# Order of the constant set-up on GpSimd, and the constant count that TensorE waits for before its warm-up

A Trainium2 kernel in raw Bass, reviewed for correctness before it was run.

## The reference

~~~python
import numpy as np
import jax
import jax.numpy as jnp
def _softmax(x, axis=-1):
    return jax.nn.softmax(x, axis=axis)
def _gelu(x):
    return jax.nn.gelu(x, approximate=True)
def _silu(x):
    return jax.nn.silu(x)
def _sigmoid(x):
    return jax.nn.sigmoid(x)
def _layernorm(x, axis=-1, eps=1e-05):
    m = jnp.mean(x, axis=axis, keepdims=True)
    v = jnp.var(x, axis=axis, keepdims=True)
    return (x - m) / jnp.sqrt(v + eps)
def _scatter_add(tgt, idx, src, axis=0):
    return tgt.at[idx].add(src)
def _segment_sum(src, seg, n):
    return jax.ops.segment_sum(src, seg, n)
kernel_name = 'mk_macaron_d1_jaxref_r8_f149ac'
def setup_inputs(seed: int=0):
    np.random.seed(seed)
    _w = jnp.asarray
    def _L0_attn_setup():
        import jax, jax.numpy as jnp
        import numpy as np
        H = 512
        D = H // 4
        key = jax.random.key(seed)
        k1, k2, k3, k4, k5 = jax.random.split(key, 5)
        x = jax.random.normal(k1, (4, 512, H), dtype=jnp.float32)
        s_in = 1.0 / np.sqrt(H)
        Wqkv = jax.random.normal(k2, (H, 3 * D), dtype=jnp.float32) * s_in
        bqkv = jax.random.normal(k3, (3 * D,), dtype=jnp.float32) * 0.01
        Wo = jax.random.normal(k4, (D, H), dtype=jnp.float32) * (1.0 / np.sqrt(D))
        bo = jax.random.normal(k5, (H,), dtype=jnp.float32) * 0.01
        return {'x': x, 'Wqkv': Wqkv, 'bqkv': bqkv, 'Wo': Wo, 'bo': bo}
    _L0_attn_in = _L0_attn_setup()
    def _L0_ffn_setup():
        import jax, jax.numpy as jnp
        import numpy as np
        TOP_K = 2
        key = jax.random.key(seed)
        k0, k1, k2 = jax.random.split(key, 3)
        B, S, D, H, E = (4, 256, 512, 512, 8)
        sc = 1.0 / np.sqrt(D).astype(np.float32)
        x = jax.random.normal(k0, (B, S, D), dtype=jnp.float32)
        W_gate = jax.random.normal(k1, (D, E), dtype=jnp.float32) * sc
        b_gate = jnp.zeros((E,), dtype=jnp.float32)
        W_e = jax.random.normal(k2, (E, D, H), dtype=jnp.float32) * sc
        b_e = jnp.zeros((E, H), dtype=jnp.float32)
        return {'x': x, 'W_gate': W_gate, 'b_gate': b_gate, 'W_e': W_e, 'b_e': b_e}
    _L0_ffn_in = _L0_ffn_setup()
    _d = {'L0_attn_x': _L0_attn_in['x'], 'L0_attn_Wqkv': _L0_attn_in['Wqkv'], 'L0_attn_bqkv': _L0_attn_in['bqkv'], 'L0_attn_Wo': _L0_attn_in['Wo'], 'L0_attn_bo': _L0_attn_in['bo'], 'L0_ffn_W_gate': _L0_ffn_in['W_gate'], 'L0_ffn_b_gate': _L0_ffn_in['b_gate'], 'L0_ffn_W_e': _L0_ffn_in['W_e'], 'L0_ffn_b_e': _L0_ffn_in['b_e']}
    _x0 = _d['L0_attn_x']
    _d['L0_attn_x'] = jax.random.normal(jax.random.fold_in(jax.random.key(seed), 1), (4, 256, 512), dtype=_x0.dtype)
    del _x0
    return _d
def reference(L0_attn_x, L0_attn_Wqkv, L0_attn_bqkv, L0_attn_Wo, L0_attn_bo, L0_ffn_W_gate, L0_ffn_b_gate, L0_ffn_W_e, L0_ffn_b_e):
    def _L0_attn_ref(x, Wqkv, bqkv, Wo, bo):
        import jax, jax.numpy as jnp
        import numpy as np
        H = 512
        D = H // 4
        B, S, C = x.shape
        d = C // 4
        qkv = jnp.einsum('bsc,cf->bsf', x, Wqkv) + bqkv
        qkv = qkv.reshape(B, S, 3, d)
        q, k, v = (qkv[:, :, 0], qkv[:, :, 1], qkv[:, :, 2])
        scale = 1.0 / jnp.sqrt(jnp.float32(d)).astype(x.dtype)
        attn = jnp.einsum('bqd,bkd->bqk', q, k) * scale
        attn = jax.nn.softmax(attn, axis=-1)
        out = jnp.einsum('bqk,bkd->bqd', attn, v)
        return jnp.einsum('bqd,dc->bqc', out, Wo) + bo
    def _L0_ffn_ref(x, W_gate, b_gate, W_e, b_e):
        import jax, jax.numpy as jnp
        import numpy as np
        TOP_K = 2
        logits = x @ W_gate + b_gate
        _, top_idx = jax.lax.top_k(logits, TOP_K)
        y_all = jax.nn.relu(jnp.einsum('bsd,edh->bseh', x, W_e) + b_e)
        y = jnp.take_along_axis(y_all, top_idx[..., None], axis=2)
        return y.mean(axis=2)
    x = L0_attn_x
    x = x + 0.5 * _L0_ffn_ref(_layernorm(x, axis=-1), L0_ffn_W_gate, L0_ffn_b_gate, L0_ffn_W_e, L0_ffn_b_e)
    x = x + _L0_attn_ref(_layernorm(x, axis=-1), L0_attn_Wqkv, L0_attn_bqkv, L0_attn_Wo, L0_attn_bo)
    x = x + 0.5 * _L0_ffn_ref(_layernorm(x, axis=-1), L0_ffn_W_gate, L0_ffn_b_gate, L0_ffn_W_e, L0_ffn_b_e)
    return x
_drawn_inputs = setup_inputs
def setup_inputs(seed=0):
    import zlib
    import numpy as np
    out = dict(_drawn_inputs(seed))
    spreads = {'L0_ffn_b_gate': (0.0, 0.1), 'L0_ffn_b_e': (0.0, 0.1)}
    factors = {'L0_attn_bqkv': 2.964, 'L0_attn_bo': 4.171}
    for name, (base, spread) in spreads.items():
        noise = np.random.default_rng([zlib.crc32(name.encode()), seed]).standard_normal(out[name].shape)
        drawn = base * np.exp(spread * noise) if base else spread * noise
        out[name] = jnp.asarray(drawn.astype(out[name].dtype))
    for name, factor in factors.items():
        out[name] = (out[name] * factor).astype(out[name].dtype)
    return out
~~~

## The kernel before

This version passed the check below.

Parts that the change does not touch are left out, as marked.

~~~python
from contextlib import ExitStack
import concourse.bass as bass
from concourse import mybir
P = 128
ALU = mybir.AluOpType
ACT = mybir.ActivationFunctionType
F32 = mybir.dt.float32
F32R = mybir.dt.float32r
BF16 = mybir.dt.bfloat16
I32 = mybir.dt.int32
U32 = mybir.dt.uint32
AX_X = mybir.AxisListType.X
EPS = 1e-5
TOP_K = 2
def macaron_kernel(nc, x_in, w_qkv, b_qkv, w_o, b_o, w_gate, b_gate, w_e, b_e, out):
    B, S, H = x_in.shape
    E, _, HO = w_e.shape
    D = w_o.shape[0]
    T = B * S
    NT = T // P
    NC = H // P
    TB = S // P
    J = NT * TOP_K
    JB = TB * TOP_K
    NS = T * TOP_K // P + E - 1
    WE = NC * H
    SCALE = float(D) ** -0.5
    HALF_MEAN = 0.5 / TOP_K
    NO_PAIR = 2 * TOP_K * T
# ... lines 30 to 33 left out
    with ExitStack() as ctx:
        def sb(name, shape, dt=F32, at=ctx):
            return at.enter_context(nc.sbuf_tensor(name, shape, dt))
        def psum(name, shape):
            return ctx.enter_context(nc.psum_tensor(name, shape, F32))
        def sem(name):
            return ctx.enter_context(nc.semaphore(name))
        xn_dram = [nc.dram_tensor(f"xn_dram{f}", [T, H], F32, kind="Internal") for f in range(2)]
        z_dram = [nc.dram_tensor(f"z_dram{f}", [TOP_K * T, H], F32, kind="Internal") for f in range(2)]
        XN = 4
        XG = 3
        YB = 3
        ZB = 2
        MR = 8
# ... lines 48 to 72 left out
        ident = sb("ident", [P, P])
        before = sb("before", [P, P], BF16)
        ones = sb("ones", [P, P], BF16)
        iota_e = sb("iota_e", [P, E])
        iota_r = sb("iota_r", [P, P], BF16)
        iota_t = sb("iota_t", [P, NS])
        thresh = sb("thresh", [P, E, NT])
        part_id = sb("part_id", [P, 1])
        place_id = sb("place_id", [P, J])
        zeros_e = sb("zeros_e", [P, E])
        ntile = sb("ntile", [P, E])
        incl = sb("incl", [P, E])
        excl = sb("excl", [P, E])
        rank_f = sb("rank_f", [P, J])
        rank_u = sb("rank_u", [P, J], U32)
        slot_r = sb("slot_r", [P, J], U32)
        rank_t = sb("rank_t", [P, J], U32)
        start_t = sb("start_t", [P, J])
        slot_t = sb("slot_t", [P, J])
        place_lo = sb("place_lo", [P, NS])
        place = sb("place", [P, NS], U32)
        tok = sb("tok", [P, NS], U32)
        eid_f = sb("eid_f", [1, NS])
        eid = sb("eid", [1, NS], I32)
        slot_tiles = sb("slot_tiles", [1, YB, -(-NS // YB)])
        used = sb("used", [1, YB, -(-NS // YB)])
        sent_all = sb("sent_all", [1, YB])
        sent_f = sb("sent_f", [1, YB])
        sent = sb("sent", [1, YB], I32)
        nmax = sb("nmax", [P, TB])
        smax = sb("smax", [P, TB])
        psumrow = sb("psumrow", [P, TB])
        pinv = sb("pinv", [P, TB])
        with ExitStack() as shared:
            xn = sb("xn", [P, XN, H], at=shared)
            xt_gate = sb("xt_gate", [P, NC, S], at=shared)
            with ExitStack() as part:
                xn_more = sb("xn_more", [P, NT - XN, H], at=part)
                ones_row = sb("ones_row", [1, P], at=part)
                in_tile = sb("in_tile", [P, J, NS], at=part)
                mark = sb("mark", [P, 2, J, NS], BF16, at=part)
                above = sb("above", [P, E, NT], at=part)
                passed = sb("passed", [1, NS, E], at=part)
                row_hot = sb("row_hot", [P, J, P], BF16, at=part)
                picked = sb("picked", [P, NT, TOP_K, E], at=part)
            with ExitStack() as part:
                xt_att = sb("xt_att", [P, NC, S], at=part)
                qk = sb("qk", [P, 2, S], at=part)
                v_ring = [sb(f"v{i}", [P, TB, D], at=part) for i in range(2)]
                prob = sb("prob", [P, TB, S], at=part)
                pt = sb("pt", [P, TB, S], at=part)
                ot = prob[:, 0, :]
                z_rows = sb("z_rows", [P, ZB, TOP_K, H], at=part)
        with ExitStack() as shared:
            xg = sb("xg", [P, XG, H], at=shared)
            xt_hi = sb("xt_hi", [P, 2, H], F32R, at=shared)
            xt_lo = sb("xt_lo", [P, 2, H], F32R, at=shared)
            ypre = sb("ypre", [P, 2, H], at=shared)
            yrow = sb("yrow", [P, YB, H], at=shared)
        with ExitStack() as shared:
            z_last = sb("z_last", [P, NT - 2 - ZB, TOP_K, H], at=shared)
        def z_slot(f, i):
            if f == 0 or i < ZB:
                return z_rows[:, i % ZB, :, :]
            return z_mid[:, i - ZB, :, :] if i < ZB + 2 else z_last[:, i - ZB - 2, :, :]
        tp_ps = [psum(f"tp_ps{i}", [P, 512]) for i in range(2)]
        y0_ps = psum("y0_ps", [P, 512])
        qk_ps = psum("qk_ps", [P, 512])
        v_ps = psum("v_ps", [P, 512])
        sp_ps = psum("sp_ps", [P, 512])
        g_ps = psum("g_ps", [P, 512])
        rk_ps = psum("rk_ps", [P, 512])
        y_ps = [y0_ps, qk_ps]
        be_ps = [y0_ps, qk_ps, v_ps, sp_ps]
        gate_ps = g_ps[0:E, 0:S]
        logit_ps = g_ps[:, S:S + TB * E].rearrange("p (t e) -> p t e", e=E)
        rank = rk_ps[:, 0:(NT + 1) * E].rearrange("p (t e) -> p t e", e=E)
        list_ps = g_ps[:, 0:2 * NS].rearrange("p (a t) -> p a t", a=2)
        CONSTS = 12 + YB
        ATT_LOADS = 5
        x_in_sem = [sem(f"x_loaded{b}") for b in range(B)]
        gate_in = sem("gate_weights_loaded")
        be_in = sem("be_loaded")
        raw_in = [sem(f"raw_loaded{n}") for n in range(2 * E)]
        att_in = sem("attention_weights_loaded")
        const_made = sem("const_made")
        const_step = sem("const_step")
        be_done = sem("be_done")
        be_copied = sem("be_copied")
        be_copied_act = sem("be_copied_act")
        hi_made = sem("hi_made")
        lo_made_dve = sem("lo_made_dve")
        lo_made_pool = sem("lo_made_pool")
        dve_step = sem("dve_step")
        var_made = sem("var_made")
        rstd_made = sem("rstd_made")
        xn_made = sem("xn_made")
        xn_stored = [sem(f"xn_stored{s}") for s in range(NT)]
        tp_full = sem("tp_full")
        tp_copied = sem("tp_copied")
        gate_done = sem("gate_done")
        gate_copied = sem("gate_copied")
        logit_done = sem("logit_done")
        logit_read = sem("logit_read")
        onehot_made = sem("onehot_made")
        rank_done = sem("rank_done")
        rank_read = sem("rank_read")
        in_tile_made = sem("in_tile_made")
        mark_made = sem("mark_made")
        row_made = sem("row_made")
        row_hot_made = sem("row_hot_made")
        list_done = sem("list_done")
        tok_made = sem("tok_made")
        eid_made = sem("eid_made")
        sent_made = sem("sent_made")
        gathered = [sem(f"gathered{s}") for s in range(XG)]
        xt_made = sem("xt_made")
        exp_done = sem("exp_done")
        ypre_made = sem("ypre_made")
        yrow_made = sem("yrow_made")
        scattered = [sem(f"scattered{s}") for s in range(YB)]
        z_in = [[sem(f"z_loaded{f}_{s}") for s in range((ZB, NT)[f])] for f in range(2)]
        z_first = [[sem(f"z_first{i}_{k}") for k in range(TOP_K)] for i in range(TB)]
        z_summed = sem("z_summed")
        x_ffn = sem("x_ffn")
        bo_added = sem("bo_added")
        qk_done = sem("qk_done")
        qk_copied = sem("qk_copied")
        v_done = sem("v_done")
        v_made = sem("v_made")
        score_done = sem("score_done")
        nmax_made = sem("nmax_made")
        prob_made = sem("prob_made")
        pt_done = sem("pt_done")
        pt_copied = sem("pt_copied")
        ot_done = sem("ot_done")
        ot_copied = sem("ot_copied")
        wo_done = sem("wo_done")
        x_att = sem("x_att")
        out_stored = sem("out_stored")
        def of(kind, b):
            return [(kind, i) for i in range(TB * b, TB * (b + 1))]
        tp_uses = [u for b in range(B) for u in of("g0", b)] + [("exp0", t) for t in range(NS)]
        tp_uses += of("att", 0)
        norms = [u for b in range(B) for u in of("g0", b)] + of("att", 0) + of("att", 1)
        for b in range(B):
            tp_uses += (of("att", b + 1) if b + 1 < B else []) + (of("g1", b - 1) if b else [])
            norms += (of("g1", b - 1) if b else []) + (of("att", b + 2) if b + 2 < B else [])
        norms += of("g1", B - 1)
        tp_uses += of("g1", B - 1) + [("exp1", t) for t in range(NS)]
        use_no = {u: n for n, u in enumerate(tp_uses)}
        norm_no = {u: n for n, u in enumerate(norms)}
        def xn_slot(n):
            return n if n < NT else n % XN
# ... lines 227 to 233 left out
        SUM_END = [3, 5, 7]
        MARK_AT = 13
        WARM_SPLIT = 6
        WARM_ATT = 14
        WARM = [14, 10]
        AHEAD = 5
        DVE_HALVES = [1, 3, 5, 7, 12, 13, 14, 15]
        POOL_HALVES = [n for n in range(2 * E) if n not in DVE_HALVES]
        BE_ACT = [E - 2, E - 1]
        def half(w, n):
            return w[:, n * (WE // 2):(n + 1) * (WE // 2)]
        def split_lo(eng, n, done):
            eng.wait_ge(hi_made, n + 1)
            eng.tensor_tensor(half(wlo, n), half(raw, n), half(whi, n).bitcast(F32),
                              ALU.subtract).then_inc(done, 1)
        HEAD, STEP = 2, 6
        LOOPS = (NS - 1 - HEAD) // STEP
        REST = HEAD + LOOPS * STEP
        def slot_uses(ring, s):
            return sum(1 for t in range(NS) if t % ring == s)
        block = ctx.enter_context(nc.Block())
        @block.sync
        def _(sp):
            for b in range(B):
                sp.dma_start(x[:, TB * b:TB * (b + 1), :],
                             x_rows[b * S:(b + 1) * S, :].rearrange("(t p) h -> p t h", p=P)
                             ).then_inc(x_in_sem[b], 16)
            for n in range(2 * E):
                if n >= AHEAD:
                    sp.wait_ge(hi_made, n - AHEAD + 1)
                rows = w_e[n // 2].rearrange("(c p) h -> p c h", p=P)
                sp.dma_start(half(raw, n).rearrange("p (c h) -> p c h", h=H),
                             rows[:, NC // 2 * (n % 2):NC // 2 * (n % 2 + 1), :]
                             ).then_inc(raw_in[n], 16)
            sp.wait_ge(gathered[XG - 1], 16)
            sp.dma_start(wqkv[:], w_qkv.rearrange("(c p) n -> p c n", p=P)).then_inc(att_in, 16)
            sp.dma_start(wo[:], w_o).then_inc(att_in, 16)
            sp.dma_start(bqk[:], b_qkv[0:2 * D].rearrange("(j d) -> d j", j=2),
                         allow_slow_non_contiguous=True).then_inc(att_in, 16)
            sp.dma_start(bv_bc[:], b_qkv[2 * D:3 * D].partition_broadcast(P)).then_inc(att_in, 16)
            sp.dma_start(bo_bc[:], b_o.partition_broadcast(P)).then_inc(att_in, 16)
            def wait_scatters(f):
                sp.wait_ge(sent_made, f + 1)
                counts = [sp.value_load(sent[0:1, s:s + 1], min_val=16 * (T * TOP_K // P // YB),
                                        max_val=16 * 2 * NS) for s in range(YB)]
                for s in range(YB):
                    sp.wait_ge(scattered[s], counts[s])
            def load_z(f, i):
                ring = (ZB, NT)[f]
                if f == 0 and i >= ZB:
                    sp.wait_ge(x_ffn, i - ZB + 1)
                if f and i == ZB + 2:
                    sp.wait_ge(tp_full, len(tp_uses))
                if f and i == ZB + 3:
                    sp.wait_ge(exp_done, 2 * NS)
                    sp.wait_ge(yrow_made, 2 * NS)
                if f == 0 and i < TB:
                    for k in range(TOP_K):
                        sp.dma_start(z_slot(f, i)[:, k, :],
                                     z_dram[f].rearrange("(k t p) h -> k t p h", k=TOP_K, p=P)[k, i]
                                     ).then_inc(z_first[i][k], 16)
                    return
                sp.dma_start(z_slot(f, i),
                             z_dram[f].rearrange("(k t p) h -> t p k h", k=TOP_K, p=P)[i]
                             ).then_inc(z_in[f][i % ring], 16)
            for f in range(2):
                wait_scatters(f)
                for i in range(NT):
                    load_z(f, i)
            for i in range(NT):
                sp.wait_ge(x_ffn, NT + i + 1)
                sp.dma_start(out_rows[i * P:(i + 1) * P, :], x[:, i, :]).then_inc(out_stored, 16)
            for s in range(YB):
                sp.wait_ge(scattered[s], 16 * 2 * slot_uses(YB, s))
            sp.wait_ge(out_stored, 16 * NT)
        @block.gpsimd
        def _(pool):
            steps = [0]
            def link(ins):
                steps[0] += 1
                ins.then_inc(const_step, 1)
                pool.wait_ge(const_step, steps[0])
            pool.memset(ones_row[:], 1.0).then_inc(const_made, 1)
            link(pool.memset(ident[:], 0.0))
            pool.affine_select(out=ident[:], in_=ident[:], compare_op=ALU.not_equal, fill=1.0, base=0,
                               pattern=[[-1, P]], channel_multiplier=1).then_inc(const_made, 1)
            pool.memset(neg_half[:], -0.5).then_inc(const_made, 1)
            pool.iota(iota_e[:], pattern=[[1, E]], base=0, channel_multiplier=0,
                      allow_small_or_imprecise_dtypes=True).then_inc(const_made, 1)
            link(pool.memset(ones[:], 1.0))
            pool.affine_select(out=before[:], in_=ones[:], compare_op=ALU.is_gt, fill=0.0, base=0,
                               pattern=[[1, P]], channel_multiplier=-1).then_inc(const_made, 1)
            pool.iota(iota_r[:], pattern=[[1, P]], base=0, channel_multiplier=0,
                      allow_small_or_imprecise_dtypes=True).then_inc(const_made, 1)
            pool.iota(iota_t[:], pattern=[[1, NS]], base=0, channel_multiplier=0,
                      allow_small_or_imprecise_dtypes=True).then_inc(const_made, 1)
            pool.iota(thresh[:], pattern=[[0, E], [P, NT]], base=0, channel_multiplier=0,
                      allow_small_or_imprecise_dtypes=True).then_inc(const_made, 1)
            pool.iota(part_id[:], pattern=[[0, 1]], base=0, channel_multiplier=1,
                      allow_small_or_imprecise_dtypes=True).then_inc(const_made, 1)
            pool.iota(place_id[:].rearrange("p (t k) -> p t k", k=TOP_K), pattern=[[P, NT], [T, TOP_K]],
                      base=-NO_PAIR, channel_multiplier=0,
                      allow_small_or_imprecise_dtypes=True).then_inc(const_made, 1)
            pool.memset(zeros_e[:], 0.0).then_inc(const_made, 1)
            for s in range(YB):
                pool.memset(sent_all[:, s:s + 1], 16.0 * slot_uses(YB, s)).then_inc(const_made, 1)
            pool.iota(slot_tiles[:], pattern=[[1, YB], [YB, -(-NS // YB)]], base=0, channel_multiplier=0,
                      allow_small_or_imprecise_dtypes=True).then_inc(const_made, 1)
            def deviations(kind, b):
                n = norm_no[(kind, TB * b)]
                s = n % MR
                pool.wait_ge(var_made, n // TB + 1)
                if n >= MR:
                    pool.wait_ge(xn_made, n - MR + TB)
                pool.tensor_tensor(rstd[:, s:s + TB], var_eps[:, s:s + TB], neg_half[:], ALU.pow
                                   ).then_inc(rstd_made, 1)
            def gather(f, t):
                if t >= XG:
                    pool.wait_ge(tp_full, use_no[(f"exp{f}", t - XG)] + 1)
                pool.indirect_dma_start(
                    out=xg[:, t % XG, :], out_offset=None, in_=xn_dram[f][:, :],
                    in_offset=bass.IndirectOffsetOnAxis(ap=tok[:, t:t + 1], axis=0)
                ).then_inc(gathered[t % XG], 16)
            def scatter(f, t):
                pool.wait_ge(yrow_made, f * NS + t + 1)
                pool.indirect_dma_start(
                    out=z_dram[f][:, :], out_offset=bass.IndirectOffsetOnAxis(ap=place[:, t:t + 1], axis=0),
                    in_=yrow[:, t % YB, :], in_offset=None, bounds_check=TOP_K * T - 1, oob_is_err=False
                ).then_inc(scattered[t % YB], 16)
            def experts(f):
                pool.wait_ge(tok_made, f + 1)
                for s in range(NT):
                    pool.wait_ge(xn_stored[s], 16 * stores_from(s, len(norms) if f else NT))
                for t in range(XG + 1):
                    gather(f, t)
                for t in range(NS):
                    if t + XG + 1 < NS:
                        gather(f, t + XG + 1)
                    scatter(f, t)
            def sum_z(f, i):
                if f:
                    pool.wait_ge(z_in[1][i], 16)
                else:
                    pool.wait_ge(z_in[0][i % ZB], 16 * (i // ZB))
                z = z_slot(f, i)
                pool.tensor_tensor(z[:, 0, :], z[:, 0, :], z[:, 1, :], ALU.add).then_inc(z_summed, 1)
            def add_bo(b):
                for i in range(TB * b, TB * (b + 1)):
                    pool.wait_ge(xn_made, norm_no[("att", i)] + 1)
                    pool.tensor_tensor(x[:, i, :], x[:, i, :], bo_bc[:], ALU.add).then_inc(bo_added, 1)
            def attention_input(b):
                for i in range(TB * b, TB * (b + 1)):
                    sum_z(0, i)
                deviations("att", b)
            for b in range(B):
                deviations("g0", b)
            for n in POOL_HALVES:
                split_lo(pool, n, lo_made_pool)
            experts(0)
            pool.wait_ge(att_in, 16 * ATT_LOADS)
            deviations("att", 0)
            attention_input(1)
            add_bo(0)
            add_bo(1)
            for b in range(B):
                if b + 2 < B:
                    for i in range(TB * (b + 2), TB * (b + 3)):
# ... lines 401 to 546 left out
        def _(pe):
            def warm_up(n, bank=rk_ps):
                for _ in range(n):
                    pe.matmul(bank[:], ones[:], ones[:].unsqueeze(1).broadcast_to([P, 4, P]),
                              start=True, stop=True)
            def broadcast_be(e):
# ... lines 553 to 583 left out
            def count(f, b):
# ... lines 585 to 589 left out
                for i in range(TB * b, TB * (b + 1)):
                    for k in range(TOP_K):
                        pe.matmul(rank[:, i, :], before[:], onehot[:, i, k, :],
                                  start=(i == 0 and k == 0), stop=False, skip_group_check=True)
                        rest = onehot[:, i, k, :].unsqueeze(1).broadcast_to([P, NT - i, E])
                        last = pe.matmul(rank[:, i + 1:NT + 1, :], ones[:], rest,
                                         start=False, stop=(i == NT - 1 and k == TOP_K - 1),
                                         skip_group_check=True)
# ... lines 598 to 635 left out
                        if t:
                            transposes(t + 1, landed(t + 1), xt_made, f * NS + t)
                        else:
                            transposes(t + 1, landed(t + 1), tp_copied, n0)
                    product(t, t, n0 + t + 1, f * NS + t + 1, f * NS + t - 1 if f or t >= 2 else None)
                transposes(0, landed(0), tp_copied, n0 - 1)
                pe.wait_ge(eid_made, f + 1)
                if f == 0:
                    warm_up(WARM_SPLIT)
                    pe.wait_ge(lo_made_dve, len(DVE_HALVES))
                    pe.wait_ge(lo_made_pool, len(POOL_HALVES))
                    pe.wait_ge(be_copied, E - len(BE_ACT))
                    pe.wait_ge(be_copied_act, len(BE_ACT))
                for t in range(HEAD):
                    tile(t)
                with pe.Fori(0, LOOPS) as r:
                    for j in range(STEP):
                        t = HEAD + j
                        transposes(t + 1, r * (16 * STEP // XG) + landed(t + 1), xt_made,
                                   r * STEP + (f * NS + t))
                        product(t, r * STEP + t, r * STEP + (n0 + t + 1), r * STEP + (f * NS + t + 1),
                                r * STEP + (f * NS + t - 1))
                for t in range(REST, NS):
                    tile(t)
            def project_qk(b):
                pe.wait_ge(tp_copied, use_no[("att", TB * (b + 1) - 1)] + 1)
                if b:
                    pe.wait_ge(qk_copied, 2 * b)
                else:
                    pe.wait_ge(ypre_made, NS)
                if b >= 2:
                    pe.wait_ge(x_att, TB * (b - 1))
                for j in range(2):
                    for c in range(NC):
                        last = pe.matmul(qk_ps[:, j * S:(j + 1) * S], wqkv[:, c, j * D:(j + 1) * D],
                                         xt_att[:, c, :], start=(c == 0), stop=(c == NC - 1))
                last.then_inc(qk_done, 1)
            def project_v(b):
                if b:
                    pe.wait_ge(v_made, b)
                for i in range(TB):
                    for c in range(NC):
                        last = pe.matmul(v_ps[:, i * D:(i + 1) * D], xt_att[:, c, i * P:(i + 1) * P],
                                         wqkv[:, c, 2 * D:3 * D], start=(c == 0), stop=(c == NC - 1))
                last.then_inc(v_done, 1)
            def scores(b):
                pe.wait_ge(qk_copied, 2 * (b + 1))
                if b:
                    pe.wait_ge(ot_copied, b)
                for q in range(TB):
                    last = pe.matmul(sp_ps[:, q * S:(q + 1) * S], qk[:, 0, q * P:(q + 1) * P],
                                     qk[:, 1, :], start=True, stop=True)
                last.then_inc(score_done, 1)
            def transpose_prob(b):
                pe.wait_ge(prob_made, TB * (b + 1))
                for k in range(TB):
                    for q in range(TB):
                        last = pe.transpose(sp_ps[:, k * S + q * P:k * S + (q + 1) * P],
                                            prob[:, q, k * P:(k + 1) * P], ident[:])
                last.then_inc(pt_done, 1)
            def mix_v(b):
                pe.wait_ge(pt_copied, b + 1)
                pe.wait_ge(v_made, b + 1)
                for k in range(TB):
                    last = pe.matmul(sp_ps[:, 0:S], v_ring[b % 2][:, k, :], pt[:, k, :],
                                     start=(k == 0), stop=(k == TB - 1))
                last.then_inc(ot_done, 1)
            def project_out(b):
                pe.wait_ge(ot_copied, b + 1)
                pe.wait_ge(qk_copied, 2 * min(b + 2, B))
                if b:
                    pe.wait_ge(x_att, TB * b)
                for q in range(TB):
                    pe.matmul(y_ps[q][:], ot[:, q * P:(q + 1) * P], wo[:], start=True, stop=True
                              ).then_inc(wo_done, 1)
            pe.wait_ge(const_made, CONSTS)
            warm_up(6)
            pe.wait_ge(be_in, 16)
            biases = list(range(E))
            for _ in range(2):
                broadcast_be(biases.pop(0))
            for b in range(B):
                transpose_xn("g0", b)
                if b:
                    transpose_logits(0, b - 1)
                broadcast_be(biases.pop(0))
                if b == 0:
                    pe.wait_ge(gate_in, 32)
                gate(0, b)
                if b:
                    count(0, b - 1)
            broadcast_be(biases.pop(0))
            transpose_logits(0, B - 1)
            count(0, B - 1)
            broadcast_be(biases.pop(0))
            token_list(0)
            experts(0)
            pe.wait_ge(z_first[0][0], 16)
            warm_up(WARM_ATT)
            pe.wait_ge(att_in, 16 * ATT_LOADS)
            transpose_xn("att", 0)
            warm_up(2)
            project_qk(0)
            project_v(0)
            for b in range(B):
                if b + 1 < B:
                    transpose_xn("att", b + 1)
                scores(b)
                if b >= 2:
                    gate(1, b - 2)
                if b + 1 < B:
                    project_qk(b + 1)
                if b >= 2:
                    transpose_logits(1, b - 2)
                transpose_prob(b)
                if b + 1 < B:
                    project_v(b + 1)
                mix_v(b)
                if b:
                    transpose_xn("g1", b - 1)
                project_out(b)
                if b >= 2:
                    count(1, b - 2)
            gate(1, B - 2)
            transpose_logits(1, B - 2)
            warm_up(3, v_ps)
            transpose_xn("g1", B - 1)
            count(1, B - 2)
            gate(1, B - 1)
            transpose_logits(1, B - 1)
            count(1, B - 1)
            token_list(1)
            experts(1)
        @block.vector
        def _(dve):
            steps = [0]
            def step(ins):
                steps[0] += 1
                ins.then_inc(dve_step, 1)
                return steps[0]
            def link(ins):
                dve.wait_ge(dve_step, step(ins))
            def copy_be(e):
                dve.wait_ge(be_done, e + 1)
                dve.tensor_copy(be_bc[:, e * H:(e + 1) * H], be_ps[e % len(be_ps)][:]).then_inc(be_copied, 1)
            def moments(kind, b):
                n = norm_no[(kind, TB * b)]
                s = n % MR
                read = []
                for i in range(TB):
                    if (kind, b) == ("att", 0):
# ... lines 787 to 808 left out
            def choose(f, b):
# ... lines 810 to 818 left out
                dve.wait_ge(logit_read, m + 1)
                link(dve.tensor_copy(topf[:], topi[:, :, 0:TOP_K]))
                dve.tensor_tensor(onehot[:, TB * b:TB * (b + 1), :, :],
                                  iota_e[:].unsqueeze(1).unsqueeze(1).broadcast_to([P, TB, TOP_K, E]),
# ... lines 823 to 844 left out
            def split_rank(f, b):
                pick_rank(f, b)
                dve.wait_ge(rank_read, f * (B + 1) + b + 1)
                link(sum_rank(b))
                link(rank_to_int(b))
                rank_row(b).then_inc(row_made, 1)
                step(rank_tile(b))
# ... lines 852 to 857 left out
            def tile_experts(f):
                link(dve.tensor_tensor(passed[:], iota_t[0:1, :].unsqueeze(2).broadcast_to([1, NS, E]),
                                       incl[0:1, :].unsqueeze(1).broadcast_to([1, NS, E]), ALU.is_ge))
                link(dve.tensor_reduce(eid_f[:], passed[:], AX_X, ALU.add))
                dve.tensor_scalar(eid[:], eid_f[:], float(E - 1), None, ALU.min).then_inc(eid_made, 1)
            def count_sent(f):
                link(dve.tensor_tensor(used[:], slot_tiles[:],
                                       incl[0:1, E - 1:E].unsqueeze(2).broadcast_to([1, YB, -(-NS // YB)]),
                                       ALU.is_lt))
                link(dve.tensor_reduce(sent_f[:], used[:], AX_X, ALU.add))
                if f == 0:
                    dve.tensor_scalar(sent[:], sent_f[:], 16.0, None, ALU.mult).then_inc(sent_made, 1)
                else:
                    link(dve.tensor_scalar(sent_f[:], sent_f[:], 16.0, None, ALU.mult))
                    dve.tensor_tensor(sent[:], sent_f[:], sent_all[:], ALU.add).then_inc(sent_made, 1)
            def route(f, halves_left):
                pick_rank(f, B - 1)
                dve.tensor_tensor(above[:], rank[:, NT, :].unsqueeze(2).broadcast_to([P, E, NT]),
                                  thresh[:], ALU.is_gt).then_inc(rank_read, 1)
                dve.wait_ge(rank_read, (f + 1) * (B + 1))
                rank_step = step(sum_rank(B - 1))
# ... lines 879 to 888 left out
                dve.wait_ge(dve_step, tile_step)
                link(dve.tensor_tensor(picked[:], onehot[:], excl[:].unsqueeze(1).unsqueeze(1)
                                       .broadcast_to([P, NT, TOP_K, E]), ALU.mult))
                link(dve.tensor_reduce(start_t[:], picked[:].rearrange("p t k e -> p (t k) e"), AX_X, ALU.add))
                link(dve.tensor_tensor(slot_t[:], start_t[:], rank_t[:], ALU.add))
                dve.tensor_tensor(in_tile[:], iota_t[:].unsqueeze(1).broadcast_to([P, J, NS]),
                                  slot_t[:].unsqueeze(2).broadcast_to([P, J, NS]), ALU.is_equal
# ... lines 896 to 903 left out
                dve.wait_ge(list_done, f + 1)
                link(dve.tensor_scalar(place_lo[:], list_ps[:, 0, :], float(NO_PAIR), None, ALU.add))
                link(dve.tensor_tensor(place[:], list_ps[:, 1, :], place_lo[:], ALU.add))
                dve.tensor_single_scalar(tok[:], place[:], T - 1, ALU.bitwise_and).then_inc(tok_made, 1)
                if f:
# ... lines 909 to 940 left out
            def add_z(f, i):
                if f == 0 and i < TB:
                    for k in range(TOP_K):
                        dve.wait_ge(z_first[i][k], 16)
                        done = dve.tensor_tensor(x[:, i, :], x[:, i, :], z_slot(0, i)[:, k, :], ALU.add)
                        if k + 1 < TOP_K:
                            link(done)
                    done.then_inc(x_ffn, 1)
                elif f == 0 or i in SUM_END:
# ... lines 950 to 952 left out
                else:
                    dve.wait_ge(z_in[1][i], 16)
                    link(dve.tensor_tensor(x[:, i, :], x[:, i, :], z_slot(1, i)[:, 0, :], ALU.add))
                    dve.tensor_tensor(x[:, i, :], x[:, i, :], z_slot(1, i)[:, 1, :], ALU.add
                                      ).then_inc(x_ffn, 1)
# ... lines 958 to 975 left out
            for _ in range(2):
                copy_be(biases.pop(0))
            dve.wait_ge(const_made, CONSTS)
            todo = list(DVE_HALVES)
            split_lo(dve, todo.pop(0), lo_made_dve)
# ... lines 981 to 1000 left out
            for b in range(B):
                dve.wait_ge(score_done, b + 1)
                if b:
                    dve.wait_ge(prob_made, TB * b)
                link(dve.tensor_reduce(smax[:], sp_ps[:].rearrange("p (q k) -> p q k", q=TB), AX_X, ALU.max))
                dve.tensor_scalar(nmax[:], smax[:], -SCALE, None, ALU.mult).then_inc(nmax_made, 1)
                if b:
# ... lines 1008 to 1024 left out
                dve.wait_ge(prob_made, TB * (b + 1))
                link(dve.reciprocal(pinv[:], psumrow[:]))
                for q in range(TB):
                    i = TB * b + q
# ... lines 1029 to 1045 left out
_INS = ['L0_attn_x', 'L0_attn_Wqkv', 'L0_attn_bqkv', 'L0_attn_Wo', 'L0_attn_bo',
        'L0_ffn_W_gate', 'L0_ffn_b_gate', 'L0_ffn_W_e', 'L0_ffn_b_e']
def kernel(**inputs):
# ... lines 1049 to 1054 left out
    for name in _INS:
        a = _np.ascontiguousarray(inputs[name])
        arrays[f"in_{name}_dram"] = a
        args.append(nc.dram_tensor(f"in_{name}_dram", a.shape, _mybir.dt.from_np(a.dtype),
                                   kind="ExternalInput").ap())
    out = nc.dram_tensor("out_0_dram", inputs['L0_attn_x'].shape, _mybir.dt.float32,
# ... lines 1061 to 1065 left out
~~~

## The change

TensorE used to wait for all fifteen constants before its warm-up matmuls and bias broadcasts, although it reads only `ones_row`, `ident`, `ones` and `before`. The change builds those first on GpSimd and lets TensorE start once `const_made` reaches `PE_CONSTS = 3`. The remaining constants follow, and VectorE still waits for the full `CONSTS`. The aim is to take several GpSimd instructions off TensorE's start.

~~~diff
--- before.py
+++ after.py
@@ -147,8 +147,9 @@
         gate_ps = g_ps[0:E, 0:S]
         logit_ps = g_ps[:, S:S + TB * E].rearrange("p (t e) -> p t e", e=E)
         rank = rk_ps[:, 0:(NT + 1) * E].rearrange("p (t e) -> p t e", e=E)
         list_ps = g_ps[:, 0:2 * NS].rearrange("p (a t) -> p a t", a=2)
+        PE_CONSTS = 3
         CONSTS = 12 + YB
         ATT_LOADS = 5
         x_in_sem = [sem(f"x_loaded{b}") for b in range(B)]
         gate_in = sem("gate_weights_loaded")
@@ -316,14 +317,14 @@
             pool.memset(ones_row[:], 1.0).then_inc(const_made, 1)
             link(pool.memset(ident[:], 0.0))
             pool.affine_select(out=ident[:], in_=ident[:], compare_op=ALU.not_equal, fill=1.0, base=0,
                                pattern=[[-1, P]], channel_multiplier=1).then_inc(const_made, 1)
+            link(pool.memset(ones[:], 1.0))
+            pool.affine_select(out=before[:], in_=ones[:], compare_op=ALU.is_gt, fill=0.0, base=0,
+                               pattern=[[1, P]], channel_multiplier=-1).then_inc(const_made, 1)
             pool.memset(neg_half[:], -0.5).then_inc(const_made, 1)
             pool.iota(iota_e[:], pattern=[[1, E]], base=0, channel_multiplier=0,
                       allow_small_or_imprecise_dtypes=True).then_inc(const_made, 1)
-            link(pool.memset(ones[:], 1.0))
-            pool.affine_select(out=before[:], in_=ones[:], compare_op=ALU.is_gt, fill=0.0, base=0,
-                               pattern=[[1, P]], channel_multiplier=-1).then_inc(const_made, 1)
             pool.iota(iota_r[:], pattern=[[1, P]], base=0, channel_multiplier=0,
                       allow_small_or_imprecise_dtypes=True).then_inc(const_made, 1)
             pool.iota(iota_t[:], pattern=[[1, NS]], base=0, channel_multiplier=0,
                       allow_small_or_imprecise_dtypes=True).then_inc(const_made, 1)
@@ -707,9 +708,9 @@
                     pe.wait_ge(x_att, TB * b)
                 for q in range(TB):
                     pe.matmul(y_ps[q][:], ot[:, q * P:(q + 1) * P], wo[:], start=True, stop=True
                               ).then_inc(wo_done, 1)
-            pe.wait_ge(const_made, CONSTS)
+            pe.wait_ge(const_made, PE_CONSTS)
             warm_up(6)
             pe.wait_ge(be_in, 16)
             biases = list(range(E))
             for _ in range(2):
~~~

## The check

The check is the build for the chip, then a run in the instruction-level simulator with its race detector on. The run must end, and the outputs must be finite and agree with the reference within bounds. The ways it can end:

A. it passes
B. a data race: two accesses to the same memory (SBUF, PSUM or DRAM) that nothing orders, a PSUM bank conflict among them
C. a semaphore race: a wait that different increments can meet, or an increment or clear that is not ordered with a wait and can change what the wait sees
D. deadlock or hang: instructions wait on each other for ever, whether the build finds the cycle, the simulator stops, or the run times out
E. NaN or inf turns up in an output or on the way
F. wrong values: finite, but they differ from the reference by more than the check allows
G. a read of memory that was never written or still holds another tile's data, or an access out of bounds
H. the build refuses the kernel: no space, an operand or instruction that the hardware rules do not allow, or a check of the builder such as low-precision accumulation
I. the chip stops the program with an error

## The review, before the run

**Count of `const_made`.** The increments are `ones_row` 1, `ident` 2, `before` 3, `neg_half` 4, `iota_e` 5, `iota_r` 6, `iota_t` 7, `thresh` 8, `part_id` 9, `place_id` 10, `zeros_e` 11, three `sent_all` 14, `slot_tiles` 15. `CONSTS = 12 + YB` is still 15. Every increment is GpSimd's, in program order, so value 3 can only mean the first three. No semaphore race and no starvation.

**What TensorE reads.**
- `warm_up` reads `ones`. Its memset is linked before the `affine_select` that makes increment 3, so it is complete.
- Transposes read `ident`, increment 2. `count` reads `before` and `ones`.
- The bias broadcast presumably reads `ones_row`, increment 1.
- `row_hot`, `mark` and `onehot` reach TensorE through semaphores raised after VectorE's constant wait. Safe.

**PSUM.** The earlier warm-up writes `rk_ps`, which nobody else touches yet. The broadcasts still wait for `be_in`, and their banks keep the same handshakes. Safe.

**VectorE.** The two `copy_be` calls used to inherit all constants through TensorE's `be_done`. They read only PSUM, and `dve.wait_ge(const_made, CONSTS)` follows at once. `iota_e`, `thresh`, `place_id` and the rest stay covered after that line.

**GpSimd reading its own constants.** This deserves the least trust. `deviations` reads `neg_half`:
`pool.tensor_tensor(rstd[:, s:s + TB], var_eps[:, s:s + TB], neg_half[:], ALU.pow)`.
GpSimd has no wait on `const_made`. Its only self-waits are the `link` calls on `const_step`.

Before the change, the order was `neg_half`, `iota_e`, then `link(pool.memset(ones[:], 1.0))`. Waiting for the `ones` memset also established that the earlier `neg_half` memset was complete, because one engine's instructions complete in order. That link covered `neg_half` without saying so.

After the change, both links come before the `neg_half` memset. From there to `deviations("g0", 0)` there are only unlinked iotas and memsets. For n = 0 that function waits only for `var_made >= 1`; the `xn_made` wait is skipped because `n < MR`.

So safety depends on whether VectorE raises `var_made` 1 after its own constant wait. The call to `moments("g0", 0)` is not shown, but the schedule points to an earlier place. Right after the constant wait comes `split_lo(dve, todo.pop(0), ...)` for half 1, which needs `hi_made >= 2`. That needs weight halves which sync loads only after all four x blocks. Moments placed after it would hold up the whole first norm, so the early moments very likely sit before the `copy_be` calls. They then depend only on `x_in_sem`, and `var_made` carries nothing about `neg_half`.

What is left is a GpSimd write and a GpSimd read of the same bytes, ordered by program order alone. The kernel treats that as insufficient elsewhere: it links `ident` and `ones` to their `affine_select`, and VectorE links its own dependent steps. A detector of unordered accesses should report `neg_half`. Each core reads only its own partitions and about ten instructions lie between, so the computed values would probably be right.

Two things could still save it: `moments` sitting after the constant wait, or a detector that accepts GpSimd program order within the same partitions.

**Other checks.** Shapes, dtypes, allocations and arithmetic are unchanged. No constant shares bytes with a buffer filled this early. No new wait can form a cycle.

Chances: A 0.41, B 0.52, C 0.02, D 0.01, E 0.01, F 0.01, G 0.01, H 0.01, I 0.00.
Forecast: B

## The result

The version failed with a data race.

~~~text
RaceCondition: Single-core race (core 0)
READ(neg_half) without proper synchronization with prior op WRITE(neg_half) which is Pool instruction #11, but this READ is only synchronized with Pool instructions through #9.
Prior Instruction I-209 :  PL Memset out=[dt.float32@neg_half_set:[[2, 128], [1, 2]]] mode=Const constant=3204448256  update:S[const_made]++1
Current Instruction I-222 :  PL TensorTensor wait:S[var_made]>=1 out=[dt.float32@rstd_set:[[8, 128], [1, 2]]] in=[dt.float32@var_eps_set:[[8, 128], [1, 2]], dt.float32@neg_half_set:[[2, 128], [1, 2]]] op=AluOpType.pow  update:S[rstd_made]++1
Prior Instruction Traceback:
  File 
~~~

## The repair

A later version passed the same check. Against the failing version:

~~~diff
--- before.py
+++ after.py
@@ -334,18 +334,19 @@
                       allow_small_or_imprecise_dtypes=True).then_inc(const_made, 1)
             pool.iota(place_id[:].rearrange("p (t k) -> p t k", k=TOP_K), pattern=[[P, NT], [T, TOP_K]],
                       base=-NO_PAIR, channel_multiplier=0,
                       allow_small_or_imprecise_dtypes=True).then_inc(const_made, 1)
             pool.memset(zeros_e[:], 0.0).then_inc(const_made, 1)
             for s in range(YB):
                 pool.memset(sent_all[:, s:s + 1], 16.0 * slot_uses(YB, s)).then_inc(const_made, 1)
             pool.iota(slot_tiles[:], pattern=[[1, YB], [YB, -(-NS // YB)]], base=0, channel_multiplier=0,
                       allow_small_or_imprecise_dtypes=True).then_inc(const_made, 1)
+            pool.wait_ge(const_made, CONSTS)
             def deviations(kind, b):
                 n = norm_no[(kind, TB * b)]
                 s = n % MR
                 pool.wait_ge(var_made, n // TB + 1)
                 if n >= MR:
                     pool.wait_ge(xn_made, n - MR + TB)
                 pool.tensor_tensor(rstd[:, s:s + TB], var_eps[:, s:s + TB], neg_half[:], ALU.pow
                                    ).then_inc(rstd_made, 1)
             def gather(f, t):
~~~

## Why

**The lines.** GpSimd writes `neg_half` once and reads it in `deviations`:

`pool.memset(neg_half[:], -0.5).then_inc(const_made, 1)`
`pool.tensor_tensor(rstd[:, s:s + TB], var_eps[:, s:s + TB], neg_half[:], ALU.pow`

In the shown set-up code and in the body of `deviations`, GpSimd never waits on `const_made`. There its waits for its own earlier work are those of `link`, on `const_step`.

**Before the change.** The order was `neg_half`, `iota_e`, then `link(pool.memset(ones[:], 1.0))`. The wait in that `link` shows that the `ones` memset is complete. The tool's wording, "synchronized with Pool instructions through", treats such a wait as covering every earlier Pool instruction too. So the link for `ones` also covered `neg_half`, though it was there for the `affine_select` that reads `ones`.

**After the change.** The link for `ones` comes first, then the `affine_select` into `before`, then the `neg_half` memset. Eleven more constant instructions follow, `iota_e` to `slot_tiles`, and none is linked. No wait then covers `neg_half` before the first `deviations`.

**The message.** The reader carries `wait:S[var_made]>=1`. The code waits for `n // TB + 1` with `TB` = 256 / 128 = 2, so the trip has `n` = 0. That is `deviations("g0", 0)`, where the `xn_made` wait is skipped because `n` is below `MR`.

The write is Pool #11 and the read is covered through #9. The instruction just ahead of the `neg_half` memset is the `affine_select` into `before`, which makes `const_made` 3. That is #10, so even it is not covered.

Hence `var_made` 1 carries neither VectorE's wait for `CONSTS` nor TensorE's wait for `PE_CONSTS`. Whatever raises it, in all likelihood VectorE's first `moments`, does so without passing through either. Coverage ends with the link for `ones`. How the tool numbers waits and earlier set-up instructions is not printed, so #9 is the `ones` memset or the wait behind it.

**The repair.** One line, `pool.wait_ge(const_made, CONSTS)`, stands after the last constant and before any call of `deviations`. `CONSTS` is 12 + 3 = 15, and the fifteenth increment is that of `slot_tiles`. When the wait passes, all fifteen counted writes are complete, `neg_half` (increment 4) among them.

It orders the write before the read and so cures the race. It cannot hang, because all fifteen increments come ahead of it in GpSimd's own stream and need no other engine. It also covers any later GpSimd read of these constants.

**What is not at fault.** `PE_CONSTS = 3` and TensorE's shorter wait remain in the version that passed. So does the new order of the constants, which was enough to expose the read but is harmless once the wait exists. A wait for `const_made >= 4` before the first `deviations` should also order the pair (not run).

**Not settled.** The place of `moments("g0", 0)` is left out; the message fixes only what its signal carries. The check stopped at the first race, but the passing version shows no other that survives the repair.

## On a chip

Probably little harm, though no chip run is shown. The Trainium skill (GPSIMD Engine Reference) says that consecutive Pool instructions are no barrier between cores and reports stale reads where a different core wrote the partitions; here, each core reads `neg_half` in the partitions that it wrote itself, with eleven constant instructions between and after the wait on `var_made`. That page does not promise the same-core case without a semaphore, so the order is not assured by it.

## The review in hindsight

The review named the fault and the right letter. The deciding step was asking what had ordered GpSimd's read of its own `neg_half` before the move. It found that the link on the `ones` memset "covered `neg_half` without saying so", and then saw that "both links come before the `neg_half` memset".

It also asked whether `var_made` could bring in VectorE's constant wait. It answered from the shown schedule: `split_lo` for half 1 needs `hi_made >= 2`, so a first norm placed after it would be held up. The tool's "through #9" confirms that the signal carries no later constant.

The 0.41 left for a pass was fair, since the call to `moments("g0", 0)` is left out. The "about ten instructions" between write and read are eleven in the printed code, which changes nothing.

## What to carry to other kernels

When set-up instructions are reordered on one engine, list for each buffer every reader, the same engine included, and name the wait that orders it before and after the move. As this checker counts, a wait on a later compute instruction also covers the earlier ones of its engine (DMAs that the engine issued are another matter: they may finish out of order), so moving a write behind the last such wait can strip cover that no line mentions. Narrowing another engine's wait is a separate question: here the narrowed wait was sound, and the stranded same-engine read was the fault.
